# A change to a kernel

A Trainium2 kernel in raw Bass. Each change is traced through the code before it is run; then its result is given, and at the end why.

## The inputs

The reference program's inputs, by name, type and shape:

~~~text
x: float32 [3125, 256]
src: int32 [50000]
dst: int32 [50000]
edge_weight1: float32 [50000, 1]
L0_gnn_mW1: float32 [513, 256]
L0_gnn_mb1: float32 [256]
L0_gnn_ln_g: float32 [256]
L0_gnn_ln_b: float32 [256]
L0_gnn_mW2: float32 [256, 256]
L0_gnn_mb2: float32 [256]
L0_gnn_uW1: float32 [512, 256]
L0_gnn_ub1: float32 [256]
L0_gnn_uW2: float32 [256, 256]
L0_gnn_ub2: float32 [256]
L0_mix_Wqkv: float32 [1536, 256]
L0_mix_Wout: float32 [256, 512]
L0_mix_bout: float32 [256]
L0_ffn_gamma: float32 [256]
L0_ffn_beta: float32 [256]
L0_ffn_Wr: float32 [256, 8]
L0_ffn_br: float32 [8]
L0_ffn_W1: float32 [8, 256, 512]
L0_ffn_b1: float32 [8, 512]
L0_ffn_W2: float32 [8, 512, 256]
L0_ffn_b2: float32 [8, 256]
~~~

## The kernel

This version passes the check below. Parts that the changes do not touch are left out, as marked.

~~~python
import concourse.bass as bass
from concourse import mybir
from contextlib import ExitStack
F32 = mybir.dt.float32
F32R = mybir.dt.float32r
F16 = mybir.dt.float16
I32 = mybir.dt.int32
U32 = mybir.dt.uint32
U16 = mybir.dt.uint16
ALU = mybir.AluOpType
ACT = mybir.ActivationFunctionType
AX = mybir.AxisListType
# ... lines 13 to 15 left out
class Steps:
    def __init__(self, engine, semaphore):
        self.engine, self.semaphore, self.count, self.turns = engine, semaphore, 0, None
    def did(self, instruction):
        instruction.then_inc(self.semaphore, 1)
        self.count += 1
    def join(self):
        self.engine.wait_ge(self.semaphore, self.count if self.turns is None else self.turns + self.count)
    def enter(self, index, first, per_turn):
        self.turns, self.start, self.per_turn = (index - first) * per_turn, self.count, per_turn
    def leave(self, trips):
        assert self.count - self.start == self.per_turn, (self.count, self.start)
        self.turns, self.count = None, self.start + self.per_turn * trips
def gps_layer(nc, x, src, dst, edge_weight1, mW1, mb1, ln_g, ln_b, mW2, mb2, uW1, ub1, uW2, ub2,
              Wqkv, Wout, bout, gamma, beta, Wr, br, W1, b1, W2, b2, out):
    N, D = x.shape
    E = src.shape[0]
    NP = 125
    NB = N // NP
    EC = E // NP
    KD = D // 128
# ... lines 37 to 45 stand in the diff
    QC = NQ // 128
    NE, _, HID = W1.shape
    HC = HID // 128
    TOPK = 2
# ... lines 50 to 58 stand in the diff
    with ctx:
        def sem(name):
            return ctx.enter_context(nc.semaphore(name))
        base = (nc.sbuf_base + 31) // 32 * 32
        place, size_of, filled, cursor = {}, {}, {}, [base]
        def region(name, size):
            place[name], size_of[name], filled[name] = cursor[0], size, 0
            cursor[0] += (size + 31) // 32 * 32
        def at(name, shape, dt, owner, byte=0):
            return nc.alloc_sbuf_tensor_at(name, shape, dt, offset=place[owner] + byte)
        def nbytes(shape, dt):
            n = {F16: 2, U16: 2}.get(dt, 4)
            for k in shape[1:]:
                n *= k
            return (n + 31) // 32 * 32
        def inside(name, shape, dt, owner):
            t = at(name, shape, dt, owner, filled[owner])
            filled[owner] += nbytes(shape, dt)
            assert filled[owner] <= size_of[owner], (owner, name, filled[owner])
            return t
        NODE = NB * D * 4
        region("res", NODE)
        region("blocks", NODE)
        assert KD * 128 == D
# ... lines 83 to 89 stand in the diff
        ctx.enter_context(nc.sbuf_tensor("arena", [128, (cursor[0] - base) // 4], F32))
        res = at("res_t", [128, NB, D], F32, "res")
        xn = at("xn_t", [128, NB, D], F32, "blocks")
        agg = at("agg_t", [128, NB, D], F32, "blocks")
        xnT = at("xnT_t", [128, NB, KD, 128], F32, "turned")
# ... lines 95 to 122 stand in the diff
        kv_sq = at("kv_sq_t", [128, 2 * NQ], F32, "work", 2048)
        k_n = [at(f"k_n{i}", [128, NQ], F32, "work", 6144 + 2048 * i) for i in range(2)]
# ... lines 125 to 151 left out
        BATCH = 5
# ... lines 153 to 158 left out
        hot = at("hot_t", [128, TURN, G, 128], F32R, "weights", filled["weights"])
# ... lines 160 to 172 left out
        ident = s("ident", [128, 128])
        iota = s("iota", [128, 256])
        earlier = s("earlier", [128, 128])
        ones = s("ones", [128, 128])
# ... lines 177 to 189 left out
        eps_col = s("eps_col", [128, 1])
# ... lines 191 to 202 stand in the diff
        wmean = at("wmean", [128, KD * 2 * HEADS], F32, "work", 15360)
# ... lines 204 to 210 stand in the diff
        place["w2c_raw"], size_of["w2c_raw"], filled["w2c_raw"] = place["weights"] + 4096, 2048, 0
# ... lines 212 to 246 left out
        to_row = inside("to_row", [128, SLOT_TILES], I32, "late")
# ... lines 248 to 267 stand in the diff
        kv_ps, sq_sb, v_sb, ss_ok, kvsd_ok, kn_ok, dots_ps = (sem(n) for n in (
            "kv_ps", "sq_sb", "v_sb", "ss_ok", "kvsd_ok", "kn_ok", "dots_ps"))
        wrg_ok, router_ps, logit0_ok, hpre_ps, mixed_ps, mixed_ok, hpre_sb = (sem(n) for n in (
            "wrg_ok", "router_ps", "logit0_ok", "hpre_ps", "mixed_ps", "mixed_ok", "hpre_sb"))
        wkv_centered, diag_ok, mixP_ps, mixP_sb, mixG_ps, mixG_sb = (sem(n) for n in (
# ... lines 273 to 287 left out
        w1_in, w2_in = sem("w1_in"), sem("w2_in")
        slot_in = [sem(f"slot_in{k}") for k in range(4)]
        added, gate_ok, sz_sb = sem("added"), sem("gate_ok"), sem("sz_sb")
        sxT_ps, sxT_sb, sh_ps, sh_pre, sh_sb, shT_ps, shT_lead, shT_sb, sy_ps, sy_sb = (sem(n) for n in (
# ... lines 292 to 302 stand in the diff
            for n in range(first, turn * trips_lo):
# ... lines 304 to 309 left out
        def after(engine, semaphore, count):
            if not isinstance(count, int) or count > 0:
                engine.wait_ge(semaphore, count)
# ... lines 313 to 336 left out
                        ex[name, skip + j] = v
# ... lines 338 to 344 stand in the diff
            sp.dma_start(wout_nat[:], Wout.rearrange("(o p) f -> p o f", p=128)).then_inc(wmix_in, 16)
            sp.dma_start(wq_nat[:], Wqkv[0:NQ, :].rearrange("(q p) c -> p q c", p=128)).then_inc(wmix_in, 16)
            sp.dma_start(res[0:NP], x.rearrange("(p t) d -> p t d", p=NP)).then_inc(x_in, 16)
# ... lines 348 to 353 left out
            with nc.allow_non_contiguous_dma("vectors of 256 values, one value a partition"):
                for t, v in ((g_col, ln_g), (b_col, ln_b), (ub1_col, ub1), (gamma_col, gamma), (beta_col, beta)):
                    sp.dma_start(t[:], v.rearrange("(k p) -> p k", p=128)).then_inc(small_in, 16)
                sp.dma_start(mb2_bc[:], mb2.partition_broadcast(128)).then_inc(small_in, 16)
                sp.dma_start(wr_sb[:], Wr.rearrange("(k p) e -> p k e", p=128)).then_inc(small_in, 16)
                sp.dma_start(br_bc[:], br.partition_broadcast(128)).then_inc(small_in, 16)
            sp.dma_start(bias_bc[:], ub2.partition_broadcast(128)).then_inc(upd_w_in, 16)
# ... lines 361 to 379 stand in the diff
            sp.dma_start(b1_bc[:].rearrange("p e h -> p (e h)"),
                         b1.rearrange("e h -> (e h)").partition_broadcast(128)).then_inc(w1_in, 16)
            sp.wait_ge(x2_ok, NB)
            for e in range(NE):
                sp.dma_start(w2_sb[:, e], W2[e].rearrange("(k p) n -> p k n", p=128)).then_inc(w2_in, 16)
# ... lines 385 to 389 left out
            sp.wait_ge(stored, 16)
        @block.gpsimd
        def _(pool):
            st = Steps(pool, pool_step)
            st.did(pool.iota(iota[:], [[1, 256]], channel_multiplier=0, allow_small_or_imprecise_dtypes=True))
# ... lines 395 to 401 stand in the diff
            pool.affine_select(out=earlier[:], in_=ones[:], compare_op=ALU.is_gt, fill=0.0, base=0,
# ... lines 403 to 435 stand in the diff
            HALF = TURN // 2
            LATER = 3
            def edge_weights(m, k):
                if here(m, UNITS):
                    after(pool, sum_ps, m - TURN + 1)
# ... lines 441 to 454 stand in the diff
                    for j in range(G):
                        q = G * (k % HALF) + j
                        pool.indirect_dma_start(
                            out=msg1[:, k, j, :], out_offset=None, in_=dst_table,
                            in_offset=bass.IndirectOffsetOnAxis(stage_idx[:, half, q:q + 1], 0))\
                            .then_inc(row_in[k], 16)
                    edge_weights(TURN * i + k - LATER, (k - LATER) % TURN)
            edge_group(0)
            edge_group(1)
            with pool.Fori(2, UNITS // TURN) as i:
# ... lines 465 to 470 stand in the diff
                      allow_small_or_imprecise_dtypes=True).then_inc(token_ok, 1)
            pool.iota(spare_row[:], [[0, 1]], base=N + 1, channel_multiplier=1,
                      allow_small_or_imprecise_dtypes=True).then_inc(token_ok, 1)
# ... lines 474 to 477 left out
            def fetch(n):
                if n < SLOT_TILES:
                    after(pool, sxT_ps, n - 3)
                    pool.indirect_dma_start(
                        out=slot_x[n % 4][:], out_offset=None, in_=xm_table,
                        in_offset=bass.IndirectOffsetOnAxis(from_row[:, n:n + 1], 0)).then_inc(slot_in[n % 4], 16)
# ... lines 484 to 497 left out
        def _(pe):
            def turn(out_, in_, rows):
                return pe.transpose(out_, in_, ident[0:rows, 0:rows])
# ... lines 501 to 506 left out
            for j in range(QC):
# ... lines 508 to 516 stand in the diff
            for k in range(KD):
# ... lines 518 to 583 left out
            for c in range(KD):
                for j in range(QC):
# ... lines 586 to 591 stand in the diff
                t0, nb = blocks[0], len(blocks)
# ... lines 593 to 783 left out
        def _(act):
            A = act.activation
            act.wait_ge(wT_ps, 1)
            A(wkvT[:, 0, :], ps[:, 4:6, :].rearrange("p a n -> p (a n)"), ACT.Copy).then_inc(wT_sb, 1)
            act.wait_ge(wT_ps, 2)
            A(wkvT[:, 1, :], ps[:, 2:4, :].rearrange("p a n -> p (a n)"), ACT.Copy).then_inc(wT_sb, 1)
# ... lines 790 to 795 stand in the diff
            for t in range(NB):
# ... lines 797 to 802 left out
            for t in range(NB):
# ... lines 804 to 812 left out
                A(kv_ss[0:NP, :], kv_ss[0:NP, :], ACT.Sqrt, bias=eps_col[0:NP, :], scale=1.0 / HD).then_inc(kvsd_ok, 1)
            act.wait_ge(mixP_ps, 1)
            A(mixP[:].rearrange("p j n -> p (j n)"), ps[:, 0:2, :].rearrange("p a n -> p (a n)"), ACT.Copy)\
                .then_inc(mixP_sb, 1)
# ... lines 817 to 822 stand in the diff
                for f in range(KD):
# ... lines 824 to 827 left out
            def edge_step(n, k):
# ... lines 829 to 835 left out
                kk = (k - 5) % TURN
# ... lines 837 to 854 left out
                if here(n, UNITS):
                    act.wait_ge(pre_sb, n + 1)
                    v = msg1[:, k].rearrange("p j n -> p (j n)")
                    A(v, v, ACT.Silu).then_inc(msg1_sb, 1)
# ... lines 859 to 861 left out
            with act.Fori(1, UNITS // TURN - 1) as i:
# ... lines 863 to 869 stand in the diff
                if c >= 2:
                    act.wait_ge(hid_ps, c - 1)
                A(aggT[c % 2][:, :, 0:len(CH[c]), :].rearrange("p k i n -> p k (i n)"), ps[:, 0:2, 0:len(CH[c]) * NP],
                  ACT.Copy).then_inc(aggT_sb, 1)
# ... lines 874 to 935 left out
        def _(dve):
            st = Steps(dve, dve_step)
            def step(ins):
# ... lines 939 to 1001 stand in the diff
            step(dve.tensor_tensor(b_col[:], b_col[:], g_col[:], ALU.subtract))
# ... lines 1003 to 1029 left out
                st.did(dve.bn_aggr(meanvar[R, t, :], stats[R, t, :]))
            st.join()
# ... lines 1032 to 1038 stand in the diff
            for t in range(NB):
                dve.wait_ge(tab_ps, t + 1)
# ... lines 1041 to 1108 left out
            def edge_step(n, k, turn_rows):
# ... lines 1110 to 1113 left out
                m_ = n + 1
                kk = (k + 1) % TURN
# ... lines 1116 to 1122 stand in the diff
                if k == 0:
                    load_blocks(mybir.EngineType.DVE, blk, n - 9, 0, 4)
# ... lines 1125 to 1162 left out
                    load_blocks(mybir.EngineType.DVE, blk, n - 6, k + 3, 4 if k == 1 else 2)
            dve.wait_ge(mixG_sb, KD)
# ... lines 1165 to 1171 stand in the diff
                st.enter(i, 1, TURN * 2 * G)
                nw.enter(i, 1, TURN // 2 * 13)
                for k in range(TURN):
# ... lines 1175 to 1181 stand in the diff
                dve.wait_ge(hid_ps, c + 1)
# ... lines 1183 to 1348 left out
~~~

## The check

Each version is built for the chip and then run in the instruction-level simulator with its race detector on. The run must end, and the outputs must be finite and agree with the reference within bounds. A version can fail by a data race, a semaphore race, a deadlock, NaN or inf, wrong values, a read of memory that it has not written, or a refusal by the build. The simulator fills memory that was never written with NaN and refuses most reads of bytes that still belong to an earlier tile.

## Change 1, to the kernel above

~~~diff
--- before.py
+++ after.py
@@ -37,9 +37,18 @@
     G = 2
     UE = 128 * G
     TURN = 10
-    UNITS = -(-((E + NB * (UE - 1)) // UE) // TURN) * TURN
+    CHUNK = 4
+    GC = 25
+    GROUPS = EC // GC
+    RUNS = -(-(NP * GC + NB * (CHUNK - 1)) // (CHUNK * 128))
+    RUN_ROWS = 128 * RUNS
+    PLACES = RUNS * CHUNK
+    UNIT_CHUNKS = UE // CHUNK
+    UNITS = ((E + NB * GROUPS * (CHUNK - 1)) // CHUNK + NB * (UNIT_CHUNKS - 1)) // UNIT_CHUNKS
     TILES = UNITS * G
-    SC = 20
+    CHUNKS = UNITS * UNIT_CHUNKS
+    LOADS = 4
+    LT = TILES // LOADS
     HD = 64
     NQ = Wqkv.shape[0] // 3
     HEADS = NQ // HD
@@ -50,9 +59,10 @@
     SLOT_TILES = (TOPK * N + NE * 127) // 128
     KT = TOPK * NB
     HR = NP + 2
+    assert EC % GC == 0 and TILES % LOADS == 0 and LT <= 128 and CHUNK * RUN_ROWS <= 4096
     assert NP * NB == N and NP * EC == E and SLOT_TILES % 2 == 0 and D == 256
     dst_table = nc.dram_tensor("dst_table", [N, D], F32).ap()
-    sorted_edges = nc.dram_tensor("sorted_edges", [128 * TILES, 4], F32).ap()
+    sorted_edges = nc.dram_tensor("sorted_edges", [2 * CHUNKS + GROUPS * RUN_ROWS, 4 * CHUNK], F32).ap()
     xm_table = nc.dram_tensor("xm_table", [N, D], F32).ap()
     total = nc.dram_tensor("total", [N + 128, D], F32).ap()
     ctx = ExitStack()
@@ -83,7 +93,7 @@
         region("turned", NODE)
         region("src_hi", NODE)
         region("src_lo", NODE)
-        region("edges", TILES * 16 + 512)
+        region("edges", TILES * 16 + 128)
         region("work", 34 * 1024)
         region("weights", 32 * 1024)
         region("small", 9600)
@@ -95,28 +105,49 @@
         src_hi = at("src_hi_t", [128, NB, D], F32R, "src_hi")
         src_lo = at("src_lo_t", [128, NB, D], F32R, "src_lo")
         recs = at("recs_t", [128, TILES, 4], F32, "edges")
-        rec_sb = at("rec_sb_t", [128, EC, 4], F32, "edges")
-        place_u = at("place_u_t", [128, EC], U16, "edges", EC * 16)
-        assert 128 * TILES < 65536
         onehot = at("onehot_t", [128, NB, EC], F16, "turned")
-        masked = at("masked_t", [128, NB, EC], U16, "turned")
-        scanned = at("scanned_t", [128, NB * EC], F16, "work")
-        src_i = at("src_i_t", [128, EC], I32, "blocks")
-        dst_i = at("dst_i_t", [128, EC], I32, "blocks", 2048)
-        blk_f = at("blk_f_t", [128, EC], F32, "blocks", 4096)
-        row_f = at("row_f_t", [128, EC], F32, "blocks", 6144)
-        rank_f = at("rank_f_t", [128, EC], F32, "blocks", 8192)
-        pos_i = at("pos_i_t", [128, EC], I32, "blocks", 10240)
-        blk_h = at("blk_h_t", [128, EC], F16, "blocks", 22528)
-        low_i = at("low_i_t", [128, EC], I32, "blocks", 12288)
-        top_i = at("top_i_t", [128, EC], I32, "blocks", 14336)
-        d2_r = at("d2_r_t", [128, EC], F32R, "blocks", 16384)
-        d2_f = at("d2_f_t", [128, EC], F32, "blocks", 18432)
-        unit_le = at("unit_le_t", [1, UNITS, NB], F16, "work")
-        defaults = at("defaults_t", [128, TILES // 10, 4], F32, "blocks", 23552)
+        early = [0]
+        def first_use(name, shape, dt, owner="blocks"):
+            t = at(name, shape, dt, owner, early[0])
+            early[0] += nbytes(shape, dt)
+            return t
+        src_i, dst_i = (first_use(n, [128, EC], I32) for n in ("src_i_t", "dst_i_t"))
+        d2_f, src_f, row_f, place_f = (first_use(n, [128, EC], F32) for n in ("d2_f_t", "src_f_t", "row_f_t", "place_f_t"))
+        place_i, place_j = (first_use(n, [128, EC], I32) for n in ("place_i_t", "place_j_t"))
+        blk_h = first_use("blk_h_t", [128, EC], F16)
+        run_of = first_use("run_of_t", [32, RUN_ROWS], F32)
+        reached = first_use("reached_t", [32, 2, RUN_ROWS], F32)
+        zero_chunks = first_use("zero_chunks_t", [128, CHUNKS * 4 * CHUNK // 128 // 8], F32)
+        assert early[0] <= NODE
+        early[0] = 20000
+        count_f, cum_f = (first_use(n, [32, EC], F32, "turned") for n in ("count_f_t", "cum_f_t"))
+        from_f = first_use("from_f_t", [32, EC], F32R, "turned")
+        group_n, group_k, group_o, group_d, group_c, first_k = (
+            first_use(n, [32, GROUPS], F32, "turned")
+            for n in ("group_n_t", "group_k_t", "group_o_t", "group_d_t", "group_c_t", "first_k_t"))
+        group_i = first_use("group_i_t", [32, GROUPS], I32, "turned")
+        unit_n = first_use("unit_n_t", [32, 1], F32, "turned")
+        unit_i = first_use("unit_i_t", [32, 1], I32, "turned")
+        unit_e = first_use("unit_e_t", [32, 1], F32, "turned")
+        assert early[0] <= NODE
+        earlier_h = at("earlier_h_t", [128, 128], F16, "src_lo")
+        pick_h = at("pick_h_t", [128, 2 * NB - 1], F16, "src_lo", 256)
+        spread_f = at("spread_f_t", [32, NB * NP], F32, "src_hi")
+        spread = at("spread_t", [32, NB * NP], F32R, "src_lo", 384)
+        unit_le = at("unit_le_t", [32, UNITS], F32, "src_lo", 12928)
+        backward = at("backward_t", [32, 32], F32, "src_lo", 13952)
+        half_col = at("half_col_t", [32, 1], F32, "src_lo", 14080)
+        assert 2 * NODE >= 2 * GC * 4 * (128 + 4 * PLACES) + GC * 4 * PLACES
+        lane_hot_e = at("lane_hot_e_t", [128, 2, GC, 128], F32R, "src_hi")
+        place_val = at("place_val_t", [128, 2, GC, 4, PLACES], F32R, "src_hi", 2 * GC * 512)
+        place_hot = at("place_hot_t", [128, GC, PLACES], F32, "src_hi", 2 * GC * 512 + 2 * GC * 16 * PLACES)
+        lane_e, place_e, dst_e, row_e = (at(n, [128, EC], F32, "work", 1600 * i)
+                                         for i, n in enumerate(("lane_e_t", "place_e_t", "dst_e_t", "row_e_t")))
+        w_hi_e, w_lo_e = (at(n, [128, EC], F32R, "work", 1600 * (4 + i)) for i, n in enumerate(("w_hi_e_t", "w_lo_e_t")))
+        sort_sb = at("sort_sb_t", [128, GROUPS, RUNS, CHUNK, 4], F32, "edges")
+        table_in = at("table_in_t", [128, LOADS, 512], F32, "work", 20480)
         bias_bc = at("bias_bc_t", [128, D], F32, "work", 32768)
         bout_bc = at("bout_bc_t", [128, D], F32, "work", 33792)
-        unit_f = at("unit_f_t", [1, UNITS], F32, "work", 16384)
         wkv_nat = at("wkv_nat_t", [128, 2 * QC, D], F32, "work", 20480)
         wout_nat = at("wout_nat_t", [128, KD, NQ], F32, "work", 28672)
         dst_stage = [at(f"dst_stage{i}", [128, D], F32, "work", 1024 * i) for i in range(2)]
@@ -191,12 +222,7 @@
         stats = s("stats", [128, NB, 6])
         meanvar = s("meanvar", [128, NB, 2])
         rstd = s("rstd", [128, NB])
-        rowcnt = s("rowcnt", [128, NB])
         cum = s("cum", [128, NB])
-        ints = at("ints", [128, NB], I32, "blocks", 24704)
-        prefix = s("prefix", [128, NB])
-        nunits = at("nunits", [128, NB], F32, "blocks", 24576)
-        ends = s("ends", [128, NB])
         unit_blk = s("unit_blk", [1, UNITS], I32)
         kv_ss = s("kv_ss", [128, 2 * HEADS])
         kv_rs = s("kv_rs", [128, HEADS])
@@ -204,7 +230,10 @@
         lb_bc = at("lb_bc_t", [128, KD, 128], F32, "work", 17408)
         shift = at("shift_t", [128, D], F32, "work", 18432)
         beta_bc = at("beta_bc_t", [128, KD, 128], F32, "work", 14336)
-        scat_idx = s("scat_idx", [128, 2, SC], I32)
+        chunk_to = s("chunk_to", [128, GROUPS, RUNS], I32)
+        run_row = s("run_row", [128, RUNS])
+        token = s("token", [128, TOPK * NB])
+        spare_row = s("spare_row", [128, 1])
         stage_idx = s("stage_idx", [128, 2, TURN], I32)
         fence = s("fence", [1, TURN])
         nw_t = s("nw_t", [128, 2, G])
@@ -248,20 +277,24 @@
         no_token = inside("no_token", [128, SLOT_TILES], F32, "late")
         gate = inside("gate", [128, SLOT_TILES + 2], F32, "late")
         gate_now = inside("gate_now", [128, 4], F32, "late")
-        token = at("token", [128, KT], F32, "small", filled["small"])
-        spare_row = at("spare_row", [128, 1], F32, "small", filled["small"] + 256)
-        scat_rec = inside("scat_rec", [128, 2, SC, 4], F32, "small")
         ps = ctx.enter_context(nc.psum_tensor("ps", [128, 8, 512], F32))
         def bank(b, n=512, rows=128, first=0):
             return ps[0:rows, b, first:first + n]
         edges_in, x_in, mw1_in, bw_in = sem("edges_in"), sem("x_in"), sem("mw1_in"), sem("bw_in")
         wmix_in, small_in, upd_w_in, uw1_in = sem("wmix_in"), sem("small_in"), sem("upd_w_in"), sem("uw1_in")
-        defaults_out, recs_in = sem("defaults_out"), sem("recs_in")
-        consts, fills, ident_ok = sem("consts"), sem("fills"), sem("ident_ok")
+        zeros_out, recs_in = sem("zeros_out"), sem("recs_in")
+        consts, fills, sort_consts = sem("consts"), sem("fills"), sem("sort_consts")
         dve_step, act_step, pool_step = sem("dve_step"), sem("act_step"), sem("pool_step")
         wT_ps, wT_sb = sem("wT_ps"), sem("wT_sb")
-        rowcnt_ok, counts_ps, pos_ok, units_ok = sem("rowcnt_ok"), sem("counts_ps"), sem("pos_ok"), sem("units_ok")
-        scattered = [sem(f"scattered{h}") for h in range(2)]
+        src_in, onehot_ok, counts_ps, chunks_ok, starts_ps, units_n_ok, first_ps = (sem(n) for n in (
+            "src_in", "onehot_ok", "counts_ps", "chunks_ok", "starts_ps", "units_n_ok", "first_ps"))
+        from_ok, place_ps, placed, runs_d_ok, runs_d_ps, bounds_ok = (sem(n) for n in (
+            "from_ok", "place_ps", "placed", "runs_d_ok", "runs_d_ps", "bounds_ok"))
+        units_le_ok, units_ps, units_ok = sem("units_le_ok"), sem("units_ps"), sem("units_ok")
+        reached_ok, sort_in, sort_ps, sort_ok, chunk_ps, chunk_ok = (sem(n) for n in (
+            "reached_ok", "sort_in", "sort_ps", "sort_ok", "chunk_ps", "chunk_ok"))
+        scattered, table_ps = sem("scattered"), sem("table_ps")
+        table_sb = sem("table_sb")
         var_ok, sd_ok, xn_ok, xnT_ps, xnT_sb = sem("var_ok"), sem("sd_ok"), sem("xn_ok"), sem("xnT_ps"), sem("xnT_sb")
         pads_ok, tab_ps, tab_sb, dst_sb = sem("pads_ok"), sem("tab_ps"), sem("tab_sb"), sem("dst_sb")
         dst_out = [sem(f"dst_out{i}") for i in range(2)]
@@ -292,11 +325,12 @@
             "sxT_ps", "sxT_sb", "sh_ps", "sh_pre", "sh_sb", "shT_ps", "shT_lead", "shT_sb", "sy_ps", "sy_sb"))
         w2_lead_ok, w2_rest_ok = sem("w2_lead_ok"), sem("w2_rest_ok")
         stored = sem("stored")
-        N_CONST, N_FILL = 4, 1
+        N_CONST, N_FILL, N_SORT = 4, 1, 6
         N_DST = [(NB + 1) // 2, NB // 2]
         SMALL = 9
         CH = [list(range(t, min(t + 4, NB))) for t in range(0, NB, 4)]
         LAST = UNITS + 9
+        PEEL = (UNITS // TURN - 1) * TURN
         def here(m, count):
             return not isinstance(m, int) or 0 <= m < count
         def steps(engine, body, first, last, trips_lo, trips_hi, turn):
@@ -338,7 +372,7 @@
         block = ctx.enter_context(nc.Block())
         @block.sync
         def _(sp):
-            sp.dma_start(src_i[0:NP, :], src.rearrange("(p c) -> p c", p=NP)).then_inc(edges_in, 16)
+            sp.dma_start(src_i[0:NP, :], src.rearrange("(p c) -> p c", p=NP)).then_inc(src_in, 16)
             sp.dma_start(dst_i[0:NP, :], dst.rearrange("(p c) -> p c", p=NP)).then_inc(edges_in, 16)
             sp.dma_start(d2_f[0:NP, :], edge_weight1.rearrange("(p c) a -> p (c a)", p=NP)).then_inc(edges_in, 16)
             sp.dma_start(wkv_nat[:], Wqkv[NQ:3 * NQ, :].rearrange("(q p) c -> p q c", p=128)).then_inc(wmix_in, 16)
@@ -361,19 +395,20 @@
             sp.dma_start(bout_bc[:], bout.partition_broadcast(128)).then_inc(upd_w_in, 16)
             sp.dma_start(uw2_sb[:], uW2.rearrange("(k p) n -> p k n", p=128)).then_inc(upd_w_in, 16)
             sp.wait_ge(fills, N_FILL)
-            reps = 10
-            sp.dma_start(sorted_edges.rearrange("(p a b) f -> p a (b f)", p=128, a=reps),
-                         defaults[:].rearrange("p b f -> p (b f)").unsqueeze(1)
-                         .broadcast_to([128, reps, TILES // 10 * 4])).then_inc(defaults_out, 16)
+            sp.dma_start(sorted_edges[0:CHUNKS].rearrange("(p a b) f -> p a (b f)", p=128, a=8),
+                         zero_chunks[:].unsqueeze(1).broadcast_to([128, 8, CHUNKS * 4 * CHUNK // 128 // 8]))\
+              .then_inc(zeros_out, 16)
+            def load_table():
+                sp.wait_ge(scattered, 16 * GROUPS * RUNS)
+                sp.dma_start(table_in[0:LT], sorted_edges[0:CHUNKS].rearrange("(g p q) f -> p g (q f)", g=LOADS, p=LT))\
+                  .then_inc(recs_in, 16)
             for t in range(NB):
                 sp.wait_ge(dst_sb, t + 1)
                 sp.dma_start(dst_table.rearrange("(p t) d -> p t d", p=NP)[:, t, :], dst_stage[t % 2][0:NP, :])\
                   .then_inc(dst_out[t % 2], 16)
+            load_table()
             sp.wait_ge(mixG_sb, KD)
             sp.dma_start(uw1_sb[:], uW1.rearrange("(k p) n -> p k n", p=128)).then_inc(uw1_in, 16)
-            for h in range(2):
-                sp.wait_ge(scattered[h], 16 * EC // 2)
-            sp.dma_start(recs[:], sorted_edges.rearrange("(p t) f -> p t f", p=128)).then_inc(recs_in, 16)
             sp.wait_ge(pre_ps, UNITS)
             for e in range(NE):
                 sp.dma_start(w1_sb[:, e], W1[e].rearrange("(k p) h -> p k h", p=128)).then_inc(w1_in, 16)
@@ -395,7 +430,7 @@
             st.did(pool.memset(ident[:], 0.0))
             st.did(pool.memset(ones[:], 1.0))
             st.did(pool.memset(eps_col[:], EPS))
-            st.did(pool.memset(defaults[:], 0.0))
+            pool.memset(zero_chunks[:], 0.0).then_inc(fills, 1)
             st.join()
             pool.affine_select(out=ident[:], in_=ident[:], compare_op=ALU.not_equal, fill=1.0, base=0,
                                pattern=[[-1, 128]], channel_multiplier=1).then_inc(consts, 1)
@@ -403,33 +438,48 @@
                                pattern=[[1, 128]], channel_multiplier=-1).then_inc(consts, 1)
             st.did(pool.affine_select(out=bw_sel[:], in_=ones[0:2, :], compare_op=ALU.is_ge, fill=0.0, base=0,
                                       pattern=[[1, 128]], channel_multiplier=-NP))
-            pool.memset(defaults[:, :, 1:2], -1.0).then_inc(fills, 1)
             st.join()
             pool.affine_select(out=bw_sel[:], in_=bw_sel[:], compare_op=ALU.is_ge, fill=0.0, base=NP - 1,
                                pattern=[[-1, 128]], channel_multiplier=NP).then_inc(consts, 1)
             pool.memset(eps2_col[:], EPS * EPS).then_inc(consts, 1)
-            pool.wait_ge(pos_ok, 1)
-            pool.wait_ge(defaults_out, 16)
+            one_h = pool.memset(earlier_h[:], 1.0)
+            st.did(one_h)
+            st.did(pool.memset(pick_h[:], 0.0))
+            st.did(pool.memset(spread_f[:], 1.0))
+            st.did(pool.memset(half_col[:], 0.5))
+            st.did(pool.iota(group_c[:], [[RUN_ROWS, GROUPS]], base=CHUNKS, channel_multiplier=0,
+                             allow_small_or_imprecise_dtypes=True))
+            st.did(pool.memset(group_k[:], 0.0))
+            st.did(pool.memset(unit_n[:], 0.0))
+            st.join()
+            pool.affine_select(out=earlier_h[:], in_=earlier_h[:], compare_op=ALU.is_gt, fill=0.0, base=0,
+                               pattern=[[1, 128]], channel_multiplier=-1).then_inc(sort_consts, 1)
+            pool.affine_select(out=pick_h[:], in_=pick_h[:], compare_op=ALU.not_equal, fill=1.0, base=1 - NB,
+                               pattern=[[1, 2 * NB - 1]], channel_multiplier=0).then_inc(sort_consts, 1)
+            st.did(pool.affine_select(out=spread_f[:], in_=spread_f[:], compare_op=ALU.is_ge, fill=0.0, base=0,
+                                      pattern=[[1, NB * NP]], channel_multiplier=-NP))
+            st.did(pool.affine_select(out=backward[:], in_=ident[0:32, 0:32], compare_op=ALU.not_equal, fill=-1.0, base=-1,
+                                      pattern=[[1, 32]], channel_multiplier=-1))
+            pool.affine_select(out=group_c[:], in_=group_c[:], compare_op=ALU.is_ge, fill=0.0, base=-NB,
+                               pattern=[[0, GROUPS]], channel_multiplier=1).then_inc(sort_consts, 1)
+            pool.iota(run_of[:], [[1, RUN_ROWS]], channel_multiplier=0,
+                      allow_small_or_imprecise_dtypes=True).then_inc(sort_consts, 1)
+            pool.iota(run_row[:], [[128, RUNS]], channel_multiplier=1,
+                      allow_small_or_imprecise_dtypes=True).then_inc(sort_consts, 1)
+            st.join()
+            pool.affine_select(out=spread[:], in_=spread_f[:], compare_op=ALU.is_ge, fill=0.0, base=NP - 1,
+                               pattern=[[-1, NB * NP]], channel_multiplier=NP).then_inc(sort_consts, 1)
             def carry_wait(k):
                 st.did(pool.tensor_tensor(fence[:, k:k + 1], eps_col[0:1, :], eps_col[0:1, :], ALU.add))
-            def scatter_group(i):
-                for h in range(2):
-                    after(pool, scattered[h], i * 16 * SC)
-                    st.did(pool.tensor_copy(scat_idx[0:NP, h, :], place_u[0:NP, bass.ds(SC * (2 * i + h), SC)]))
-                    st.did(pool.tensor_copy(scat_rec[0:NP, h], rec_sb[0:NP, bass.ds(SC * (2 * i + h), SC), :]))
-                    st.join()
-                    carry_wait(h)
-                    for c in range(SC):
-                        pool.indirect_dma_start(
-                            out=sorted_edges, out_offset=bass.IndirectOffsetOnAxis(scat_idx[0:NP, h, c:c + 1], 0),
-                            in_=scat_rec[0:NP, h, c, :], in_offset=None).then_inc(scattered[h], 16)
-            scatter_group(0)
-            pool.wait_ge(pos_ok, 2)
-            with pool.Fori(1, EC // (2 * SC)) as i:
-                st.enter(i, 1, 6)
-                scatter_group(i)
-            st.leave(EC // (2 * SC) - 1)
-            pool.wait_ge(recs_in, 16)
+            pool.wait_ge(zeros_out, 16)
+            for g in range(GROUPS):
+                pool.wait_ge(sort_ok, g + 1)
+                pool.wait_ge(chunk_ok, g + 1)
+                for j in range(RUNS):
+                    pool.indirect_dma_start(
+                        out=sorted_edges, out_offset=bass.IndirectOffsetOnAxis(chunk_to[:, g, j:j + 1], 0),
+                        in_=sort_sb[:, g, j].rearrange("p c f -> p (c f)"), in_offset=None).then_inc(scattered, 16)
+            pool.wait_ge(table_sb, LOADS)
             pool.wait_ge(mixG_sb, KD)
             for i in range(2):
                 pool.wait_ge(dst_out[i], 16 * N_DST[i])
@@ -441,14 +491,15 @@
                     pool.tensor_tensor(hot[:, k, :, NP:HR], recs[:, bass.ds(G * m, G), 2:4],
                                        ones[:, 0:G * 2].rearrange("p (a b) -> p a b", a=G), ALU.mult)\
                         .then_inc(hot_weight, 1)
-            def edge_group(i):
-                for k in range(TURN):
+            def edge_group(i, turn=TURN):
+                for k in range(turn):
                     half = k // HALF
                     if k % HALF == 0:
-                        for q in range(k, k + HALF):
+                        some = min(HALF, turn - k)
+                        for q in range(k, k + some):
                             after(pool, row_in[q], 32 * i)
-                        st.did(pool.tensor_copy(stage_idx[:, half, :],
-                                                recs[:, bass.ds(G * (TURN * i + k), TURN), 0]))
+                        st.did(pool.tensor_copy(stage_idx[:, half, 0:G * some],
+                                                recs[:, bass.ds(G * (TURN * i + k), G * some), 0]))
                         st.join()
                     after(pool, msg1n_sb, TURN * (i - 1) + k + 1)
                     carry_wait(k)
@@ -465,6 +516,8 @@
                 st.enter(i, 2, 2 + TURN)
                 edge_group(i)
             st.leave(UNITS // TURN - 2)
+            if UNITS % TURN:
+                edge_group(UNITS // TURN, UNITS % TURN)
             for m in range(UNITS - LATER, UNITS):
                 edge_weights(m, m % TURN)
             pool.iota(token[:], [[0, TOPK], [1, NB]], base=1, channel_multiplier=NB,
@@ -508,9 +561,52 @@
                 for o in range(KD):
                     m = turn(bank(j // 2, 128, first=j % 2 * D + o * 128), wout_nat[:, o, j * 128:j * 128 + 128], 128)
             m.then_inc(wT_ps, 1)
-            pe.wait_ge(rowcnt_ok, 1)
-            pe.matmul(bank(6, NB), earlier[0:NP, :], rowcnt[0:NP, :], start=True, stop=True)
-            pe.matmul(bank(6, NB, first=32), ones[0:NP, :], rowcnt[0:NP, :], start=True, stop=True).then_inc(counts_ps, 1)
+            pe.wait_ge(sort_consts, N_SORT)
+            for b in range(NB):
+                pe.wait_ge(onehot_ok, b + 1)
+                m = pe.matmul(bank(6, EC, rows=NB), pick_h[0:NP, NB - 1 - b:2 * NB - 1 - b], onehot[0:NP, b, :],
+                              start=(b == 0), stop=(b == NB - 1))
+            m.then_inc(counts_ps, 1)
+            pe.wait_ge(chunks_ok, 1)
+            pe.matmul(bank(7, GROUPS, rows=NB + 1, first=320), earlier[0:NB, 0:NB + 1], group_k[0:NB, :],
+                      start=True, stop=True).then_inc(starts_ps, 1)
+            pe.wait_ge(units_n_ok, 1)
+            pe.matmul(bank(6, 1, rows=NB + 1, first=EC), earlier[0:NB, 0:NB + 1], unit_n[0:NB, :],
+                      start=True, stop=True).then_inc(first_ps, 1)
+            pe.wait_ge(from_ok, 1)
+            pe.wait_ge(wT_sb, KD + 1)
+            for b in range(NB):
+                if b >= 4:
+                    pe.wait_ge(placed, b - 3)
+                pe.matmul(bank(b % 4, EC, rows=NP), earlier_h[0:NP, 0:NP], onehot[0:NP, b, :], start=True, stop=False)
+                pe.matmul(bank(b % 4, EC, rows=NP), spread[0:NB, b * NP:b * NP + NP], from_f[0:NB, :],
+                          start=False, stop=True).then_inc(place_ps, 1)
+                if b == 3:
+                    pe.wait_ge(runs_d_ok, 1)
+                    pe.matmul(bank(7, GROUPS, rows=NB + 1, first=352), backward[0:NB + 1, 0:NB + 1],
+                              group_d[0:NB + 1, :], start=True, stop=True).then_inc(runs_d_ps, 1)
+                    pe.wait_ge(units_le_ok, 1)
+                    pe.matmul(bank(6, UNITS, rows=1), ones[0:NB, 0:1], unit_le[0:NB, :], start=True, stop=True)\
+                      .then_inc(units_ps, 1)
+            pe.wait_ge(placed, NB)
+            pe.wait_ge(bounds_ok, 1)
+            for g in range(GROUPS):
+                pe.wait_ge(sort_in, 5 * (g + 1))
+                if g >= 2:
+                    pe.wait_ge(sort_ok, g - 1)
+                    pe.wait_ge(chunk_ok, g - 1)
+                for c in range(GC):
+                    m = pe.matmul(bank(g % 2, 4 * PLACES), lane_hot_e[0:NP, g % 2, c, :],
+                                  place_val[0:NP, g % 2, c].rearrange("p v t -> p (v t)"),
+                                  start=(c == 0), stop=(c == GC - 1))
+                m.then_inc(sort_ps, 1)
+                pe.wait_ge(reached_ok, g + 1)
+                for j in range(RUNS):
+                    m = pe.matmul(bank(4 + g % 2, 1, first=j), reached[0:NB + 1, g % 2, j * 128:j * 128 + 128],
+                                  group_n[0:NB + 1, g:g + 1], start=True, stop=True)
+                m.then_inc(chunk_ps, 1)
+            pe.wait_ge(sort_ok, GROUPS)
+            pe.wait_ge(chunk_ok, GROUPS)
             pe.wait_ge(wrg_ok, 1)
             for k in range(KD):
                 pe.matmul(bank(7, NE, first=256), ones[:], wrc[:, k, :], start=(k == 0), stop=(k == KD - 1))
@@ -586,6 +682,14 @@
                     m = pe.matmul(bank(2 + c, D), wq_nat[:, j, c * 128:c * 128 + 128], mixP[:, j, :],
                                   start=(j == 0), stop=(j == QC - 1))
                 m.then_inc(mixG_ps, 1)
+            pe.wait_ge(recs_in, 16)
+            for g in range(LOADS):
+                if g >= 2:
+                    pe.wait_ge(table_sb, g - 1)
+                for v in range(4):
+                    m = turn(bank(6 + g % 2, LT, first=v * LT), table_in[0:LT, g].rearrange("p (e f) -> p f e", f=4)[:, v, :],
+                             LT)
+                m.then_inc(table_ps, 1)
             pe.wait_ge(mixG_sb, KD)
             pe.wait_ge(uw1_in, 16)
             for c, blocks in enumerate(CH):
@@ -790,6 +894,22 @@
             act.wait_ge(wT_ps, 3)
             A(woutT[:].rearrange("p j n -> p (j n)"), ps[:, 0:2, :].rearrange("p a n -> p (a n)"), ACT.Copy)\
                 .then_inc(wT_sb, 1)
+            act.wait_ge(sort_consts, N_SORT)
+            act.wait_ge(bounds_ok, 1)
+            def reach(g):
+                if g >= 2:
+                    act.wait_ge(chunk_ps, g - 1)
+                A(reached[0:NB + 1, g % 2], run_of[0:NB + 1], ACT.Sign, bias=group_o[0:NB + 1, g:g + 1]).then_inc(act_step, 1)
+                act.wait_ge(act_step, g + 1)
+                A(reached[0:NB + 1, g % 2], reached[0:NB + 1, g % 2], ACT.Identity, bias=half_col[0:NB + 1, :], scale=0.5)\
+                    .then_inc(reached_ok, 1)
+            reach(0)
+            for g in range(GROUPS):
+                if g + 1 < GROUPS:
+                    reach(g + 1)
+                act.wait_ge(sort_ps, g + 1)
+                A(sort_sb[:, g].rearrange("p j c f -> p f j c"),
+                  bank(g % 2, 4 * PLACES).rearrange("p (f j c) -> p f j c", f=4, c=CHUNK), ACT.Copy).then_inc(sort_ok, 1)
             act.wait_ge(consts, N_CONST)
             act.wait_ge(var_ok, 1)
             A(rstd[0:NP], meanvar[0:NP, :, 1], ACT.Sqrt, bias=eps_col[0:NP, :]).then_inc(sd_ok, 1)
@@ -817,6 +937,11 @@
             for c in range(KD):
                 act.wait_ge(mixG_ps, c + 1)
                 A(mixG[:, c, :], bank(2 + c, D), ACT.Copy, scale=1.0 / N).then_inc(mixG_sb, 1)
+            act.wait_ge(scattered, 16 * GROUPS * RUNS)
+            for g in range(LOADS):
+                act.wait_ge(table_ps, g + 1)
+                A(recs[:, g * LT:g * LT + LT, :].rearrange("p t f -> p f t"),
+                  bank(6 + g % 2, 4 * LT).rearrange("p (f t) -> p f t", f=4), ACT.Copy).then_inc(table_sb, 1)
             act.wait_ge(small_in, 16 * SMALL)
             for c, blocks in enumerate(CH):
                 act.wait_ge(hpre_ps, c + 1)
@@ -863,7 +988,7 @@
                 pairs = TURN // 2 * i
                 for k in range(TURN):
                     edge_step(TURN * i + k, k)
-            for n in range(UNITS - TURN, LAST):
+            for n in range(PEEL, LAST):
                 edge_step(n, n % TURN)
             def copy_sums(c):
                 act.wait_ge(aggT_ps, c + 1)
@@ -939,63 +1064,91 @@
                 st.did(ins)
                 st.join()
             R = slice(0, NP)
-            dve.wait_ge(edges_in, 48)
-            dve.wait_ge(consts, N_CONST)
-            step(dve.tensor_copy(rank_f[R], src_i[R]))
-            step(dve.tensor_scalar(row_f[R], rank_f[R], 1.0 / NB, 0.5 / NB - 0.5, ALU.mult, ALU.add))
+            B, C = slice(0, NB), slice(0, NB + 1)
+            dve.wait_ge(src_in, 16)
+            step(dve.tensor_copy(src_f[R], src_i[R]))
+            step(dve.tensor_scalar(row_f[R], src_f[R], 1.0 / NB, 0.5 / NB - 0.5, ALU.mult, ALU.add))
             step(dve.tensor_scalar(row_f[R], row_f[R], ROUND, None, ALU.add))
             step(dve.tensor_scalar(row_f[R], row_f[R], -ROUND, None, ALU.add))
-            step(dve.scalar_tensor_tensor(blk_f[R], row_f[R], -float(NB), rank_f[R], ALU.mult, ALU.add))
-            step(dve.tensor_copy(blk_h[R], blk_f[R]))
+            step(dve.scalar_tensor_tensor(blk_h[R], row_f[R], -float(NB), src_f[R], ALU.mult, ALU.add))
             for b in range(NB):
-                st.did(dve.tensor_scalar(onehot[R, b, :], blk_h[R], float(b), None, ALU.is_equal))
-            st.join()
-            flat = onehot[R].rearrange("p b c -> p (b c)")
-            step(dve.tensor_tensor_scan(scanned[R], flat, flat, 0.0, ALU.add, ALU.bypass))
-            last = scanned[R].rearrange("p (b c) -> p b c", b=NB)[:, :, EC - 1]
-            step(dve.tensor_copy(cum[R], last))
-            step(dve.tensor_copy(rowcnt[R, 0:1], cum[R, 0:1]))
-            st.did(dve.tensor_tensor(rowcnt[R, 1:NB], cum[R, 1:NB], cum[R, 0:NB - 1], ALU.subtract))
-            st.join()
-            step(dve.tensor_tensor(cum[R], cum[R], rowcnt[R], ALU.subtract))
-            dve.tensor_copy(stats[R, 0, 0:1], cum[R, 0:1]).then_inc(rowcnt_ok, 1)
-            step(dve.tensor_copy(rec_sb[R, :, 0], dst_i[R]))
-            step(dve.tensor_copy(rec_sb[R, :, 1], row_f[R]))
-            step(dve.tensor_copy(d2_r[R], d2_f[R]))
-            step(dve.tensor_copy(rec_sb[R, :, 2], d2_r[R].bitcast(F32)))
-            step(dve.tensor_tensor(rec_sb[R, :, 3], d2_f[R], d2_r[R].bitcast(F32), ALU.subtract))
+                dve.tensor_scalar(onehot[R, b, :], blk_h[R], float(b), None, ALU.is_equal).then_inc(onehot_ok, 1)
+            dve.wait_ge(edges_in, 32)
+            st.did(dve.tensor_copy(dst_e[R], dst_i[R]))
+            st.did(dve.tensor_scalar(row_e[R], row_f[R], 1.0, None, ALU.add))
+            step(dve.tensor_copy(w_hi_e[R], d2_f[R]))
+            st.did(dve.tensor_tensor(w_lo_e[R], d2_f[R], w_hi_e[R].bitcast(F32), ALU.subtract))
             dve.wait_ge(counts_ps, 1)
-            step(dve.tensor_copy(prefix[:], bank(6, NB)))
-            step(dve.tensor_scalar(ends[:], bank(6, NB, first=32), float(UE - 1), None, ALU.add))
-            step(dve.tensor_copy(ints[:], ends[:]))
-            step(dve.tensor_scalar(ints[:], ints[:], 8, None, ALU.logical_shift_right))
-            step(dve.tensor_copy(nunits[:], ints[:]))
-            step(dve.tensor_tensor_scan(ends[:], nunits[:], nunits[:], 0.0, ALU.add, ALU.bypass))
-            step(dve.tensor_tensor(nunits[:], ends[:], nunits[:], ALU.subtract))
-            step(dve.scalar_tensor_tensor(prefix[:], nunits[:], float(UE), prefix[:], ALU.mult, ALU.add))
-            step(dve.scalar_tensor_tensor(prefix[R], prefix[R], -1.0, cum[R], ALU.add, ALU.subtract))
-            for first, end in ((0, 2 * SC), (2 * SC, EC)):
-                C = slice(first, end)
-                for b in range(NB):
-                    st.did(dve.scalar_tensor_tensor(masked[R, b, C], scanned[R, b * EC + first:b * EC + end],
-                                                    prefix[R, b:b + 1], onehot[R, b, C], ALU.add, ALU.mult))
-                st.join()
-                step(dve.tensor_reduce(rank_f[R, C], masked[R, :, C].rearrange("p b c -> p c b"), AX.X, ALU.add))
-                step(dve.tensor_copy(pos_i[R, C], rank_f[R, C]))
-                step(dve.tensor_scalar(low_i[R, C], pos_i[R, C], 127, None, ALU.bitwise_and))
-                step(dve.tensor_scalar(top_i[R, C], pos_i[R, C], 7, None, ALU.logical_shift_right))
-                step(dve.tensor_copy(rank_f[R, C], low_i[R, C]))
-                step(dve.tensor_copy(blk_f[R, C], top_i[R, C]))
-                step(dve.scalar_tensor_tensor(rank_f[R, C], rank_f[R, C], float(TILES), blk_f[R, C],
-                                              ALU.mult, ALU.add))
-                dve.tensor_copy(place_u[R, C], rank_f[R, C]).then_inc(pos_ok, 1)
-            step(dve.tensor_tensor(unit_le[:], ends[0:1].unsqueeze(1).broadcast_to([1, UNITS, NB]),
-                                   iota[0:1, 0:UNITS].unsqueeze(2).broadcast_to([1, UNITS, NB]), ALU.is_le))
-            step(dve.tensor_reduce(unit_f[:], unit_le[:], AX.X, ALU.add))
-            step(dve.tensor_scalar(unit_f[:], unit_f[:], float(NB - 1), None, ALU.min))
-            step(dve.tensor_copy(unit_blk[:], unit_f[:]))
-            step(dve.tensor_copy(unit_f[:], unit_blk[:]))
-            dve.memset(nw_t[:], 1.0).then_inc(units_ok, 1)
+            dve.wait_ge(sort_consts, N_SORT)
+            step(dve.tensor_copy(count_f[B], bank(6, EC, rows=NB)))
+            step(dve.tensor_tensor_scan(cum_f[B], count_f[B], count_f[B], 0.0, ALU.add, ALU.bypass))
+            by_group = lambda t: t[B].rearrange("p (g c) -> p g c", c=GC)
+            step(dve.tensor_tensor(count_f[B], cum_f[B], count_f[B], ALU.subtract))
+            step(dve.tensor_tensor(group_n[B], by_group(cum_f)[:, :, GC - 1], by_group(count_f)[:, :, 0], ALU.subtract))
+            step(dve.tensor_scalar(group_i[B], group_n[B], float(CHUNK - 1), None, ALU.add))
+            step(dve.tensor_scalar(group_i[B], group_i[B], 2, None, ALU.logical_shift_right))
+            step(dve.tensor_copy(group_k[B], group_i[B]))
+            dve.tensor_copy(nw_t[B, 0, 0:1], group_k[B, 0:1]).then_inc(chunks_ok, 1)
+            step(dve.tensor_reduce(unit_n[B], group_k[B], AX.X, ALU.add))
+            step(dve.tensor_scalar(unit_i[B], unit_n[B], float(UNIT_CHUNKS - 1), None, ALU.add))
+            step(dve.tensor_scalar(unit_i[B], unit_i[B], 6, None, ALU.logical_shift_right))
+            step(dve.tensor_copy(unit_n[B], unit_i[B]))
+            dve.tensor_copy(nw_t[B, 0, 0:1], unit_n[B]).then_inc(units_n_ok, 1)
+            step(dve.tensor_tensor_scan(first_k[B], group_k[B], group_k[B], 0.0, ALU.add, ALU.bypass))
+            step(dve.tensor_tensor(first_k[B], first_k[B], group_k[B], ALU.subtract))
+            step(dve.tensor_tensor(group_c[B], group_c[B], first_k[B], ALU.add))
+            dve.wait_ge(starts_ps, 1)
+            starts = bank(7, GROUPS, rows=NB + 1, first=320)
+            step(dve.scalar_tensor_tensor(group_d[B], starts[B], float(CHUNK), by_group(count_f)[:, :, 0], ALU.mult, ALU.subtract))
+            dve.tensor_tensor(by_group(from_f), by_group(count_f), group_d[B].unsqueeze(2).broadcast_to([NB, GROUPS, GC]),
+                              ALU.add).then_inc(from_ok, 1)
+            dve.wait_ge(from_ok, 1)
+            st.did(dve.tensor_scalar(group_o[C], starts, -1.0, 0.5, ALU.mult, ALU.add))
+            step(dve.tensor_tensor(group_c[C], group_c[C], starts, ALU.subtract))
+            dve.wait_ge(first_ps, 1)
+            units = bank(6, 1, rows=NB + 1, first=EC)
+            dve.scalar_tensor_tensor(group_d[C], units.broadcast_to([NB + 1, GROUPS]), float(UNIT_CHUNKS), group_c[C],
+                                     ALU.mult, ALU.add).then_inc(runs_d_ok, 1)
+            step(dve.tensor_tensor(unit_e[B], units[B], unit_n[B], ALU.add))
+            dve.tensor_scalar(unit_le[B], iota[B, 0:UNITS], unit_e[B], None, ALU.is_ge).then_inc(units_le_ok, 1)
+            for b in range(NB):
+                dve.wait_ge(place_ps, b + 1)
+                after(dve, placed, b)
+                dve.copy_predicated(place_f[R], onehot[R, b, :].bitcast(U16), bank(b % 4, EC, rows=NP)).then_inc(placed, 1)
+                if b == 4:
+                    dve.wait_ge(runs_d_ps, 1)
+                    step(dve.tensor_copy(group_n[C], bank(7, GROUPS, rows=NB + 1, first=352)))
+                    dve.tensor_copy(nw_t[C, 0, 0:1], group_n[C, 0:1]).then_inc(bounds_ok, 1)
+                    dve.wait_ge(units_ps, 1)
+                    step(dve.tensor_scalar(unit_blk[:], bank(6, UNITS, rows=1), float(NB - 1), None, ALU.min))
+                    dve.memset(nw_t[:], 1.0).then_inc(units_ok, 1)
+            dve.wait_ge(placed, NB)
+            step(dve.tensor_copy(place_i[R], place_f[R]))
+            step(dve.tensor_scalar(place_j[R], place_i[R], 2, 127, ALU.logical_shift_right, ALU.bitwise_and))
+            step(dve.tensor_copy(lane_e[R], place_j[R]))
+            step(dve.tensor_scalar(place_j[R], place_i[R], 9, 2, ALU.logical_shift_right, ALU.logical_shift_left))
+            step(dve.tensor_scalar(place_i[R], place_i[R], CHUNK - 1, None, ALU.bitwise_and))
+            step(dve.tensor_tensor(place_e[R], place_i[R], place_j[R], ALU.add))
+            def land(g):
+                dve.wait_ge(chunk_ps, g + 1)
+                dve.tensor_tensor(chunk_to[:, g], bank(4 + g % 2, RUNS), run_row[:], ALU.add).then_inc(chunk_ok, 1)
+            for g in range(GROUPS):
+                if g >= 2:
+                    dve.wait_ge(sort_ps, g - 1)
+                Q = slice(GC * g, GC * g + GC)
+                wide = lambda v, n: v[R, Q].unsqueeze(2).broadcast_to([NP, GC, n])
+                dve.tensor_tensor(lane_hot_e[R, g % 2], iota[R, 0:128].unsqueeze(1).broadcast_to([NP, GC, 128]),
+                                  wide(lane_e, 128), ALU.is_equal).then_inc(sort_in, 1)
+                after(dve, sort_in, 5 * g)
+                step(dve.tensor_tensor(place_hot[R], iota[R, 0:PLACES].unsqueeze(1).broadcast_to([NP, GC, PLACES]),
+                                       wide(place_e, PLACES), ALU.is_equal))
+                for v, value in enumerate((dst_e, row_e, w_hi_e, w_lo_e)):
+                    value = value if v < 2 else value[:].bitcast(F32)
+                    dve.tensor_tensor(place_val[R, g % 2, :, v], place_hot[R], wide(value, PLACES), ALU.mult)\
+                       .then_inc(sort_in, 1)
+                if g:
+                    land(g - 1)
+            land(GROUPS - 1)
             dve.wait_ge(small_in, 16 * SMALL)
             for k in range(KD):
                 st.did(dve.tensor_scalar(w2c[:, k, :], w2c_raw[:, k, :], g_col[:, k:k + 1], None, ALU.mult))
@@ -1032,7 +1185,7 @@
             dve.tensor_copy(nw_t[R, 0, 0:1], meanvar[R, 0, 0:1]).then_inc(var_ok, 1)
             dve.wait_ge(sd_ok, 1)
             step(dve.reciprocal(rstd[R], rstd[R]))
-            dve.wait_ge(defaults_out, 16)
+            dve.wait_ge(zeros_out, 16)
             for t in range(NB):
                 dve.tensor_scalar(xn[R, t, :], res[R, t, :], meanvar[R, t, 0:1], rstd[R, t:t + 1],
                                   ALU.subtract, ALU.mult).then_inc(xn_ok, 1)
@@ -1116,7 +1269,7 @@
                 if here(m_, UNITS):
                     after(dve, sum_ps, m_ - TURN + 1)
                     rows = recs[:, bass.ds(G * m_, G), 1:2]
-                    dve.tensor_tensor(hot[:, kk, :, 0:NP], iota[:, 0:NP].unsqueeze(1).broadcast_to([128, G, NP]),
+                    dve.tensor_tensor(hot[:, kk, :, 0:NP], iota[:, 1:NP + 1].unsqueeze(1).broadcast_to([128, G, NP]),
                                       rows.broadcast_to([128, G, NP]), ALU.is_equal).then_inc(hot_ready, 1)
                 if k % 2:
                     rstd_step(0, slot, pair_on)
@@ -1165,7 +1318,7 @@
             step(dve.tensor_copy(w2_hi[:], w2c[:]))
             step(dve.tensor_tensor(w2_lo[:], w2c[:], w2_hi[:].bitcast(F32), ALU.subtract))
             dve.tensor_copy(ident_r[:], ident[:]).then_inc(w2_split, 1)
-            dve.wait_ge(recs_in, 16)
+            dve.wait_ge(table_sb, LOADS)
             for n in range(-1, TURN):
                 edge_step(n, n % TURN, 32)
             with dve.Fori(1, UNITS // TURN - 1) as i:
@@ -1175,7 +1328,7 @@
                     edge_step(TURN * i + k, k, 32 * i + 32)
             st.leave(UNITS // TURN - 2)
             nw.leave(UNITS // TURN - 2)
-            for n in range(UNITS - TURN, LAST):
+            for n in range(PEEL, LAST):
                 edge_step(n, n % TURN, 32 * (n // TURN) + 32)
             def add_hidden(c):
                 blocks = CH[c]
~~~

### Trace

1. The diff, in order.
- Constants: CHUNK, GC, GROUPS, RUNS, PLACES; UNITS is no longer rounded to TURN.
- DRAM: `sorted_edges` becomes rows of 16 floats.
- SBUF: `edges` shrinks. New overlays are laid in `blocks`, `turned`, `src_hi`, `src_lo` and `work`. `chunk_to`, `run_row`, `token` and `spare_row` go in small storage.
- Semaphores: about 25 new ones replace `rowcnt_ok`, `pos_ok`, `defaults_out` and the `scattered` pair.
- SP: zero fill, then a table load after `scattered`.
- Pool: sort constants, 112 scatters, a partial last turn.
- PE: counts in bank 6, starts in bank 7, places in banks 0-3, sort in banks 0-1, chunk rows in banks 4-5, table transposes in banks 6-7.
- ACT: `reach`, `sort_sb` copies, `recs` copies, `PEEL`.
- DVE: the counting and placing code is replaced; the row comparison uses `iota[:, 1:NP + 1]`.

2. Sizes. The old `ints` at byte 24704 of `blocks` needs NODE = NB*1024 above that, so NB is at least 25. `spread` from 384 to `unit_le` at 12928 allows 12544 bytes, so NB*125*4 gives NB = 25. The 1600-byte spacing of `lane_e` and the 20000 bytes given to `onehot` match EC = 400. Then GROUPS = 16, RUNS = ceil(3200/512) = 7, RUN_ROWS = 896, PLACES = 28. UNITS = (12800 + 1575)//64 = 224, TILES = 448, CHUNKS = 14336, LT = 112. The asserts hold: 3584 is below 4096 and 112 below 128.

3. `blocks`: eight arrays of 1600, then 800, 3584, 7168 and 896, total 25248 of 25600. `turned`: 20000 + 4800 + 384 + 64 + 96 = 25344. Both fit. `sort_sb` and `recs` are each 7168 bytes in a 7296-byte region. ACT writes `recs` after `act.wait_ge(scattered, 16 * GROUPS * RUNS)`, that is 1792, when all reads of `sort_sb` have ended. This overlay is ordered.

4. Counting in PSUM. Bank 6 holds the counts at columns 0-399, and `first_ps` writes column 400. Its start flag clears bits over the bank and leaves the data, as the Trainium skill's PSUM page states. DVE's read of the counts precedes `units_n_ok`. The `unit_le` matmul overwrites columns 0-223 after `units_le_ok`, which follows the joined read of `units`. Bank 7 at column 352 is written after `runs_d_ok`, behind the reads of `starts`. These close.

5. Placement. For b = 0 to 3 PE uses banks 0-3 after `wT_sb` 3; b = 4 waits for `placed` 1, and b = 24 for 21. DVE reads bank b % 4 after `place_ps` b+1. Sorting begins after `placed` 25, so banks 0-1 are free then.

6. The overlay of `src_hi` and `src_lo`. The regions are adjacent, 25600 bytes each. `lane_hot_e` takes 2*25*512 = 25600, all of `src_hi`. `place_val` starts at `2 * GC * 512` = 25600, that is byte 0 of `src_lo`. One slot is 25*4*28*4 = 11200 bytes: slot 0 covers `src_lo` 0-11200, slot 1 covers 11200-22400, and `place_hot` covers 22400-25200. Which constants lie there? `earlier_h`, `pick_h`, `spread`, `unit_le` at 12928, `backward` at 13952, `half_col` at 14080.

7. Last readers of the first five: `pick_h` is read before `counts_ps`, `earlier_h` and `spread` before `place_ps` 25, `backward` before `runs_d_ps`, `unit_le` before `units_ps`. DVE waits for each of these before the sort loop. `spread_f` in `src_hi` is read by Pool before `sort_consts` 6. All are dead by then.

8. Is `half_col` dead too? ACT runs `ACT.Identity, bias=half_col[0:NB + 1, :], scale=0.5` in `reach(g)` for every g from 0 to 15. Its bytes 14080-14084 are 2880 into slot 1, float 720: c = 6, v = 1, place 20, since 6*112 + 28 + 20 = 720. DVE writes that float on partitions 0-124 at g = 1, by `dve.tensor_tensor(place_val[R, g % 2, :, v], ...)` with v = 1, so partitions 0-25 of `half_col` are hit.

9. Does a wait order that write against the ACT reads? At g = 1 DVE has no `sort_ps` wait, because that needs g >= 2. It runs `after(dve, sort_in, 5)`, its own increments, and then writes. `land(0)`, with `chunk_ps` 1, comes only after the four writes. Earlier DVE waits from the placement loop on, its own steps aside, are `place_ps`, `runs_d_ps`, `units_ps` and `placed`. PE's placement loop never waits for `reached_ok`, so none of these carries ACT's progress through `reach(0)` or `reach(1)`. ACT starts `reach(0)` from `bounds_ok`, raised at b = 4, and waits on nothing from DVE's sort loop. So the reads of `half_col` in `reach(0)` and `reach(1)` and the write at g = 1 are unordered.

10. A later trip: `reach(2)` waits for `chunk_ps` 1, which follows `sort_in` 5, while the slot 1 writes bring `sort_in` to 7-10. That pair is unordered too. `reach(3)` waits for `chunk_ps` 2, which PE raises after `sort_in` 10; it reads after the g = 1 write and takes 0 or a one-based row in place of 0.5. DVE's next slot 1 write, at g = 3, waits for `sort_ps` 2, with no tie to `reach(3)`. The values would be damaged as well: `reached` would no longer be 0 or 1, and chunk destinations would move. `half_col` is never rewritten.

11. Remaining places. `reached` slots: `reach(g)` waits for `chunk_ps` g-1, so the matmul reading that slot has ended. Banks 4-5 for g wait for `chunk_ok` g-1. Table banks 6-7: g = 2 waits for `table_sb` 1. `hot` still has units 0-223 through `here(m, UNITS)`; the peel runs 210 to 232, and Pool's first two groups, its loop of 2 to 21 and one extra group of four units cover 224. `copy_predicated` has one PSUM tensor input, the legal number. No build refusal is seen in the printed lines.

12. The overlay of `half_col` with slot 1 of `place_val` is unordered on every schedule. It occurs at the first groups, before a damaged output could be compared. A detector of unordered accesses should meet it first; on a chip, wrong chunk rows or an out-of-range scatter would be the later effect. The forecast is a data race.

Verdict before the run: it fails with a data race (chance of passing: 4 in 100).

### Result

The version failed with a data race.

~~~text
RaceCondition: Single-core race (core 0)
WRITE(place_val_t_90) without proper synchronization with prior op READ(half_col_t_88) which is Activation instruction #7, but this WRITE is only synchronized with Activation instructions through #3.
Prior Instruction I-6568 : ACT Activation wait:S[act_step]>=2 out=[dt.float32@reached_t_67_set+896:[[1792, 26], [1, 896]]] in=[dt.float32@reached_t_67_set+896:[[1792, 26], [1, 896]], dt.float32@half_col_t_88_set:[[1, 26], [1, 1]], 0.5, 0] func=ActivationFunctionType.Identity  update:S[reached_ok]++1
Current Instruction I-8154 : DVE TensorTensor out=[dt.float32r@place_val_t_90_set+2828:[[5600, 125], [112, 25], [1, 28]]] in=[dt.float32@place_hot_t_91_set:[[700, 125], [1, 700]], dt.float32@row_e_t_95_set+25:[[400, 125], [1, 25], [0, 28]]] op=AluOpType.mult  update:S[sort_in]++1
~~~

## Trying a fix

Steps 8 and 9 found this. The READ of `half_col_t_88` is Activation #7, `reach(1)`'s Identity. The WRITE at `place_val_t_90_set+2828` is 2800 + 28: slot 1, v = 1. The constant needs bytes that live past `reach(15)`; `blocks`, beside `run_of`, has them.

~~~diff
--- before.py
+++ after.py
@@ -119,4 +119,5 @@
         reached = first_use("reached_t", [32, 2, RUN_ROWS], F32)
         zero_chunks = first_use("zero_chunks_t", [128, CHUNKS * 4 * CHUNK // 128 // 8], F32)
+        half_col = first_use("half_col_t", [32, 1], F32)
         assert early[0] <= NODE
         early[0] = 20000
@@ -137,5 +138,4 @@
         unit_le = at("unit_le_t", [32, UNITS], F32, "src_lo", 12928)
         backward = at("backward_t", [32, 32], F32, "src_lo", 13952)
-        half_col = at("half_col_t", [32, 1], F32, "src_lo", 14080)
         assert 2 * NODE >= 2 * GC * 4 * (128 + 4 * PLACES) + GC * 4 * PLACES
         lane_hot_e = at("lane_hot_e_t", [128, 2, GC, 128], F32R, "src_hi")
~~~

`half_col` takes 32 bytes at 25248 of `blocks`, ending at 25280 of 25600, outside every sort buffer. DVE next overwrites those bytes through `xn`, after `sd_ok`, which ACT raises behind all its `reach` calls; `run_of` already relies on that order. No count changes. The remaining risk is a second fault hidden behind the early stop, likely in the table load, its PSUM banks or the partial last turn, where left-out lines matter. Chance of passing: 75 in 100.

The patched version passed the check.

The run confirms, in the simulator alone since the patched version was not run on a chip, that the race is gone and that none of the faults feared behind it showed. It is a cure: `half_col` gets bytes of its own through the sort loop, with no wait added. It gives up no overlap of work and no part of the change, only 32 of the 352 spare bytes in `blocks`. That `xn` is the next user of those bytes is read from the printed lines alone; for the left-out lines it rests on the passing run.

## Why change 1 failed

The rule that decides the case comes from the message: a write must be synchronized with the earlier read of its bytes. DVE's waits before the write at g = 1 reach ACT only through #3, the last `wT_sb` copy. Nothing protected these lines before the change, because `half_col`, `reach` and `place_val` all came with it.

A chip would be harmed (not run): `reach(3)` waits `chunk_ps` 2, after the g = 1 write, and reads 0 or a row number instead of 0.5, so chunk destinations go wrong.

The trace in hindsight. The forecast of a data race was right. Steps 8 and 9 decided it, and both hold. The sizes inferred in step 2 are borne out by the message: 26 partitions of `reached` agree with NB = 25, 400 with EC, 700 = 25\*28 with PLACES, 896 with RUN_ROWS. The message names the pair of step 9 with `reach(1)`; the pairs of step 10 and the damaged values were not reached by the run. The passing run of the patched version bears out, for the simulator, what steps 3 to 7 and 11 found in order.

To carry over. When constants are overlaid with a double-buffered tile, compute which slot and element covers each constant and check that its last reader, on every engine and in every loop trip, is ordered before the first write of that slot. A constant read throughout the loop does not die with its neighbours.
